# A change to a kernel

A Trainium2 kernel in raw Bass. Each change is traced through the code before it is run; then its result is given, and at the end why.

## The inputs

From the reference program:

~~~python
kernel_name = 'mk_gnn_ffn_d4_gnn_r16_c24d12'
~~~

The reference program's inputs, by name, type and shape:

~~~text
x: float32 [3125, 256]
src: int32 [53125]
dst: int32 [53125]
edge_attr_64: float32 [53125, 64]
edge_weight: float32 [53125]
L0_gnn_W: float32 [256, 256]
L0_gnn_b: float32 [256]
L0_gnn_a_src: float32 [1, 8, 32]
L0_gnn_a_trg: float32 [1, 8, 32]
L0_ffn_Wr: float32 [256, 8]
L0_ffn_br: float32 [8]
L0_ffn_W1: float32 [8, 256, 512]
L0_ffn_b1: float32 [8, 512]
L0_ffn_W2: float32 [8, 512, 256]
L0_ffn_b2: float32 [8, 256]
L0_ffn_gamma: float32 [256]
L0_ffn_beta: float32 [256]
L1_gnn_weight: float32 [256, 256]
L1_ffn_router_w1: float32 [256, 128]
L1_ffn_router_b1: float32 [128]
L1_ffn_router_w2: float32 [128, 6]
L1_ffn_router_b2: float32 [6]
L1_ffn_expert_w1: float32 [6, 256, 256]
L1_ffn_expert_b1: float32 [6, 256]
L1_ffn_expert_w2: float32 [6, 256, 256]
L1_ffn_expert_b2: float32 [6, 256]
L1_ffn_expert_w3: float32 [6, 256, 256]
L1_ffn_expert_b3: float32 [6, 256]
L2_gnn_W1: float32 [256, 256]
L2_gnn_b1: float32 [256]
L2_gnn_W2: float32 [256, 256]
L2_gnn_b2: float32 [256]
L2_gnn_W3: float32 [256, 256]
L2_gnn_b3: float32 [256]
L2_ffn_router_w: float32 [32, 256]
L2_ffn_router_b: float32 [32]
L2_ffn_W1: float32 [32, 256, 64]
L2_ffn_b1: float32 [32, 64]
L2_ffn_W2: float32 [32, 64, 256]
L2_ffn_b2: float32 [32, 256]
L3_gnn_W1: float32 [320, 256]
L3_gnn_b1: float32 [256]
L3_gnn_W2: float32 [256, 256]
L3_gnn_b2: float32 [256]
L3_gnn_Wg: float32 [320, 256]
L3_gnn_bg: float32 [256]
L3_gnn_gamma: float32 [256]
L3_gnn_beta: float32 [256]
L3_ffn_gamma: float32 [256]
L3_ffn_beta: float32 [256]
L3_ffn_Wr: float32 [256, 8]
L3_ffn_br: float32 [8]
L3_ffn_W1: float32 [8, 256, 512]
L3_ffn_b1: float32 [8, 512]
L3_ffn_W2: float32 [8, 512, 256]
L3_ffn_b2: float32 [8, 256]
~~~

## The kernel

This version passes the check below. Parts that the changes do not touch are left out, as marked.

~~~python
from contextlib import ExitStack
import concourse.bass as bass
from concourse import mybir
F32 = mybir.dt.float32
I32 = mybir.dt.int32
F32R = mybir.dt.float32r
ALU = mybir.AluOpType
ACT = mybir.ActivationFunctionType
X = mybir.AxisListType.X
RMAX = bass.bass_isa.ReduceOp.max
P = 128
NT = 25
# ... lines 13 to 18 left out
D = 256
KD = D // 128
RING = 5
# ... lines 22 to 44 left out
        self.sem = sem
        self.base = 0
    def at(self, n):
        return n + self.base
    def passed(self, n):
        self.base += n
class Signals:
    def __init__(self, sig):
        self.loaded = sig("loaded")
        self.chain = sig("chain")
        self.act_step = sig("act_step")
        self.pe_step = sig("pe_step")
        self.pool_step = sig("pool_step")
        self.gate_pool = sig("gate_pool")
        self.gate_act = sig("gate_act")
        self.gate_pe = sig("gate_pe")
        self.rows_ready = sig("rows_ready")
# ... lines 62 to 67 stand in the diff
        self.agg_ready = sig("agg_ready")
        self.added = sig("added")
        self.staged = sig("staged")
        self.tile_ready = sig("tile_ready")
        self.hid_ready = sig("hid_ready")
        self.hid_done = sig("hid_done")
        self.y_ready = sig("y_ready")
        self.y_done = sig("y_done")
        self.pre_ready = sig("pre_ready")
        self.relu_done = sig("relu_done")
        self.gpre_done = sig("gpre_done")
        self.gate_done = sig("gate_done")
        self.core_ready = sig("core_ready")
        self.msg_done = sig("msg_done")
# ... lines 82 to 99 left out
class Chain:
    def __init__(self, eng, steps):
        self.eng = eng
        self.steps = steps
        self.count = 0
    def mark(self, ins):
        self.count += 1
        ins.then_inc(self.steps.sem, 1)
    def wait(self):
        self.eng.wait_ge(self.steps.sem, self.steps.at(self.count))
# ... lines 110 to 116 left out
def rounds(eng, count, body):
    for i in range(count):
# ... lines 119 to 122 left out
def build_in(nc, io, out, ctx):
    def sb(name, shape, dt=F32, c=ctx):
        return c.enter_context(nc.sbuf_tensor(name, shape, dt))
    def sig(name):
        return Signal(ctx.enter_context(nc.semaphore(name)))
    TSMAX = max(2 * NT + 8, NT + 32) - 1
    xres = sb("xres", [P, NT, D])
# ... lines 130 to 141 left out
    small = sb("small", [P, 8, NT])
    ps = ctx.enter_context(nc.psum_tensor("ps", [128, 8, 512], F32))
# ... lines 144 to 197 left out
    def count_cells(dve):
# ... lines 199 to 208 left out
        nc.vector.tensor_tensor_scan(times_seen[:], again, ones[:, 0:1].to_broadcast([128, RUN]), 0.0, ALU.mult, ALU.add).then_inc(ch.sem, 1)
        nc.vector.tensor_tensor(found, found, trash, ALU.subtract).then_inc(ch.sem, 1)
# ... lines 211 to 228 left out
    def count_loops(dve, c0):
# ... lines 230 to 236 left out
        nc.vector.tensor_scalar(near, near, ROUND, float(CW + 1), ALU.subtract, ALU.mult).then_inc(ch.sem, 1)
# ... lines 238 to 246 left out
        def _(pool):
            count_edges(pool, many)
    def normalize(tag, src, gamma=None, beta=None, to_xn=False, to_featT=False, table=None, scale=None, add_to_x=False, count=0):
        with ExitStack() as c:
            gb = sb(tag + "_gb", [P, 2, D], F32, c) if gamma is not None else None
            mean2, diff, m2, var, sd, rstd, mean = (small[:, k, :] for k in range(7))
# ... lines 253 to 255 left out
            with nc.Block() as block:
# ... lines 257 to 259 left out
                def _(sp):
                    if gamma is not None:
                        sp.dma_start(gb[:, 0, :], gamma.partition_broadcast(P)).then_inc(g.loaded.sem, 16)
                        sp.dma_start(gb[:, 1, :], beta.partition_broadcast(P)).then_inc(g.loaded.sem, 16)
# ... lines 264 to 272 left out
                def _(dve):
# ... lines 274 to 280 left out
                    nc.vector.tensor_tensor(diff, stats[:, :, 1], stats[:, :, 4], ALU.subtract).then_inc(ch.sem, 1)
# ... lines 282 to 286 left out
                    nc.vector.scalar_tensor_tensor(var, var, D / 4.0, m2, ALU.mult, ALU.add).then_inc(g.pool_step.sem, 1)
                    dve.wait_ge(g.pool_step.sem, g.pool_step.at(1))
                    nc.vector.tensor_scalar(var, var, 1.0 / D, EPS, ALU.mult, ALU.add).then_inc(ch.sem, 1)
                    dve.wait_ge(g.act_step.sem, g.act_step.at(1))
                    nc.vector.reciprocal(rstd, sd).then_inc(g.pool_step.sem, 1)
                    dve.wait_ge(g.pool_step.sem, g.pool_step.at(2))
                    if scale is not None:
                        nc.vector.tensor_tensor(rstd, rstd, scale[:], ALU.mult).then_inc(g.pool_step.sem, 1)
                        dve.wait_ge(g.pool_step.sem, g.pool_step.at(3))
# ... lines 296 to 318 left out
                    def add_lot(i, first):
# ... lines 320 to 322 left out
                        for j in range(RING):
                            n = RING * i + j
                            nc.vector.tensor_scalar(stage[0:P, j, 0:D], src[:, bass.ds(n, 1), :].rearrange("p a d -> p (a d)"), mean[:, bass.ds(n, 1)],
                                                    rstd[:, bass.ds(n, 1)], ALU.subtract, ALU.mult).then_inc(ch.sem, 1)
                        lot = stage[0:P, :, 0:D]
                        for q, op in ((0, ALU.mult), (1, ALU.add)):
                            dve.wait_ge(ch.sem, ch.at(c0 + RING + q))
                            nc.vector.tensor_tensor(lot, lot, gb[:, q:q + 1, :].to_broadcast([P, RING, D]), op).then_inc(ch.sem, 1)
# ... lines 331 to 335 left out
                def _(act):
                    act.wait_ge(g.chain.sem, g.chain.at(PRE))
                    nc.scalar.activation(sd, var, ACT.Sqrt).then_inc(g.act_step.sem, 1)
                    def body(i, first):
                        for j in range(RING):
# ... lines 341 to 344 left out
                            if to_featT:
                                act.wait_ge(g.turned.sem, g.turned.at(n + 1))
                                nc.scalar.copy(featT[:, :, bass.ds(P * n, P)],
                                               ps[:, j, 0:KD * P].rearrange("p (k t) -> p k t", k=KD)).then_inc(g.evicted.sem, 1)
# ... lines 349 to 351 left out
                def _(pe):
                    def body(i, first):
                        for j in range(RING):
                            n = RING * i + j
                            pe.wait_ge(g.rows_ready.sem, g.rows_ready.at(n + 1))
                            if not first:
                                pe.wait_ge(g.evicted.sem, g.evicted.at(n - RING + 1))
# ... lines 359 to 375 left out
    NLOT = NT // RING
    def lot_of(i):
        return range(RING * i, RING * (i + 1))
    def moments(chain, i, src):
        lot = slice(RING * i, RING * (i + 1))
# ... lines 381 to 383 left out
        chain.wait()
        chain.mark(nc.vector.tensor_tensor(diff, stats[:, lot, 1], stats[:, lot, 4], ALU.subtract))
        chain.mark(nc.vector.tensor_tensor(m2, stats[:, lot, 2], stats[:, lot, 5], ALU.add))
        chain.wait()
        chain.mark(nc.vector.scalar_tensor_tensor(var, diff, D / 4.0, diff, ALU.mult, ALU.mult))
        chain.mark(nc.vector.scalar_tensor_tensor(mean, diff, -0.5, stats[:, lot, 1], ALU.mult, ALU.add))
        chain.wait()
        nc.vector.tensor_tensor(var, var, m2, ALU.add).then_inc(g.var_ready.sem, 1)
    def deviation(act, i, done, twice=False):
        lot = slice(RING * i, RING * (i + 1))
        grow, plus = ((1.0 + EPS) / D, eps2) if twice else (1.0 / D, eps1)
        act.wait_ge(g.var_ready.sem, g.var_ready.at(done + 1))
        nc.scalar.activation(small[:, 4, lot], small[:, 0, lot], ACT.Sqrt, bias=plus[:], scale=grow).then_inc(g.sd_ready.sem, 1)
    def scales(dve, chain, i, done, offset=True, by=None):
        lot = slice(RING * i, RING * (i + 1))
        mean, sd, rstd, nb = (small[:, k, lot] for k in range(3, 7))
        dve.wait_ge(g.sd_ready.sem, g.sd_ready.at(done + 1))
        chain.mark(nc.vector.reciprocal(rstd, sd))
        chain.wait()
        if by is not None:
            chain.mark(nc.vector.tensor_tensor(rstd, rstd, by[:, lot], ALU.mult))
            chain.wait()
        if offset:
            nc.vector.scalar_tensor_tensor(nb, mean, -1.0, rstd, ALU.mult, ALU.mult).then_inc(g.scaled.sem, 1)
    def row_of(act, t, src, lots_done):
        if t % RING == 0:
            act.wait_ge(g.scaled.sem, g.scaled.at(lots_done + 1))
        nc.scalar.activation(xn[:, t, :], src(t), ACT.Identity, bias=small[:, 6, t:t + 1], scale=small[:, 5, t:t + 1]).then_inc(g.xn_copied.sem, 1)
# ... lines 412 to 415 left out
    def turn_row(pe, t, bank):
        pe.wait_ge(g.xn_copied.sem, g.xn_copied.at(t + 1))
        if t >= 2:
            pe.wait_ge(g.evicted.sem, g.evicted.at(t - 1))
# ... lines 420 to 422 left out
    def turned_row(act, t, bank):
        act.wait_ge(g.turned.sem, g.turned.at(t + 1))
        nc.scalar.copy(featT[:, :, P * t:P * (t + 1)], ps[:, bank + t % 2, 0:KD * 128].rearrange("p (k t) -> p k t", k=KD)).then_inc(g.evicted.sem, 1)
# ... lines 426 to 518 left out
    def begin(hst, own, shift, top, zeros, sums):
# ... lines 520 to 526 left out
        mean2, diff, m2, var, sd, rstd, mean = (small[:, k, :] for k in range(7))
        with ExitStack() as c:
# ... lines 529 to 534 left out
            part = sb("part", [128, 2], F32, c)
# ... lines 536 to 545 left out
            count = [0]
# ... lines 547 to 576 left out
                    def mark(ins):
                        count[0] += 1
                        ins.then_inc(ch.sem, 1)
                        return count[0]
# ... lines 581 to 608 left out
                    at["runs"] = mark(nc.vector.tensor_copy(run_f[:], run_i[:]))
# ... lines 610 to 697 left out
                    sp.wait_ge(g.chain.sem, g.chain.at(at["runs"]))
# ... lines 699 to 753 left out
    def att_pass(own, hst, shift, top, sums, zeros):
        LOTS = AL
        with ExitStack() as c:
            R = LOTS * ER
# ... lines 758 to 775 left out
                def _(pool):
                    gathers(pool, t_att, rows, R, g.msg_done)
# ... lines 778 to 956 left out
                def _(pool):
                    gathers(pool, table, rows, GR, g.agg_ready)
# ... lines 959 to 972 left out
                def _(act):
                    for l in range(NL):
                        if l >= KEPT:
                            act.wait_ge(slot_stored[l % KEPT].sem, slot_stored[l % KEPT].at(16 * (l // KEPT)))
                        act.wait_ge(g.pre_ready.sem, g.pre_ready.at(2 * l + 2))
                        nc.scalar.copy(kept[:, l % KEPT], ps[:, AB:AB + 2, :]).then_inc(g.hid_done.sem, 1)
# ... lines 979 to 1047 left out
                def _(pool):
                    nc.gpsimd.partition_all_reduce(top[:, 1, 0:1], top[:, 0, 0:1], EC, RMAX).then_inc(g.pool_step.sem, 1)
                @block.vector
                def _(dve):
                    nc.vector.tensor_tensor(flat(own), flat(own), flat(shift), ALU.subtract).then_inc(g.chain.sem, 1)
                @block.scalar
                def _(act):
                    act.wait_ge(g.chain.sem, g.chain.at(1))
                    nc.scalar.activation(flat(own), flat(own), ACT.Exp)
                    act.wait_ge(g.pool_step.sem, g.pool_step.at(1))
                    nc.scalar.activation(flat(shift), flat(shift), ACT.Exp, bias=top[0:P, 1, 0:1], scale=-1.0).then_inc(g.act_step.sem, 1)
                @block.vector
                def _(dve):
                    dve.wait_ge(g.act_step.sem, g.act_step.at(1))
                    nc.vector.scalar_tensor_tensor(flat(shift), flat(shift), 1e-10, flat(own), ALU.mult, ALU.add)
# ... lines 1063 to 1066 left out
                def _(dve):
                    nc.vector.tensor_scalar(deg[:, 1, :], deg[:, 0, :], 1.0, None, ALU.add).then_inc(g.chain.sem, 1)
                    dve.wait_ge(g.act_step.sem, g.act_step.at(1))
                    nc.vector.reciprocal(dinv[:], deg[:, 0, :]).then_inc(g.chain.sem, 1)
                @block.scalar
                def _(act):
                    act.wait_ge(g.chain.sem, g.chain.at(1))
                    nc.scalar.activation(deg[:, 0, :], deg[:, 1, :], ACT.Sqrt).then_inc(g.act_step.sem, 1)
            g.chain.passed(2), g.act_step.passed(1)
    def finish_sums(rw1, rb1, rw2, rb2, rh, L, E, many):
        RH = 128
        AB, ABANKS, ZB, HB, LB = 0, 3, 3, 5, 7
# ... lines 1079 to 1084 left out
                def _(pool):
                    count_edges(pool, many)
                @block.sync
                def _(sp):
                    sp.dma_start(w[:], halves(io["L1_gnn_weight"])).then_inc(g.loaded.sem, 16)
                    sp.dma_start(rw1[:], halves(io["L1_ffn_router_w1"])).then_inc(g.loaded.sem, 16)
                    sp.dma_start(rw2[:], io["L1_ffn_router_w2"]).then_inc(g.loaded.sem, 16)
                    sp.dma_start(rb2[:], io["L1_ffn_router_b2"].partition_broadcast(P)).then_inc(g.loaded.sem, 16)
                    with nc.allow_non_contiguous_dma(reason="128 numbers"):
                        sp.dma_start(rb1[:], io["L1_ffn_router_b1"].rearrange("(p a) -> p a", a=1)).then_inc(g.loaded.sem, 16)
                    store_rows(sp)
# ... lines 1096 to 1166 left out
    def convolutions():
        LAYERS = 3
        NQ = len(QUARTERS)
# ... lines 1170 to 1172 left out
        with ExitStack() as c:
# ... lines 1174 to 1185 left out
            def part(q, half):
# ... lines 1187 to 1207 left out
            with nc.Block() as block:
                @block.gpsimd
                def _(pool):
                    nc.gpsimd.iota(featT[:, 0, 0:N], [[1, N]], base=0, channel_multiplier=0, allow_small_or_imprecise_dtypes=True).then_inc(g.pool_step.sem, 1)
                    for l, q, s, n in all_halves():
                        pool.wait_ge(g.high_kept.sem, g.high_kept.at(n + 1))
                        nc.gpsimd.tensor_tensor(low[:, n % HR, :], source(l)[:, s, :], high[:, n % HR, :].bitcast(F32), ALU.subtract).then_inc(g.low_kept.sem, 1)
# ... lines 1215 to 1234 left out
                def _(pe):
# ... lines 1236 to 1274 left out
                    def weigh(l, q, i):
                        n = tile_number(l, q, i)
                        pe.wait_ge(g.loaded.sem, g.loaded.at(32 * (l + 1)))
                        pe.wait_ge(g.evicted.sem, g.evicted.at(4 * (NQ * l + q + 1)))
# ... lines 1279 to 1284 left out
                    for l in range(LAYERS):
                        for q in range(NQ):
                            before = (l, q - 1) if q > 0 else (l - 1, NQ - 1)
# ... lines 1288 to 1316 left out
                def _(dve):
                    def shared_low(l):
                        dve.wait_ge(g.shared_kept.sem, g.shared_kept.at(2 * l + 1))
                        nc.vector.tensor_tensor(shared[:, 1, :], ps[:, 4, 0:D], shared[:, 0, :].bitcast(F32), ALU.subtract).then_inc(g.shared_kept.sem, 1)
                    def keep(l, q):
                        c0 = QUARTERS[q][0] * P
                        dve.wait_ge(g.closed.sem, g.closed.at(NQ * l + q + 1))
                        for k in range(KD):
                            for half in range(2):
                                at = part(q, half)
                                nc.vector.tensor_copy(featT[:, k, c0 + at.start:c0 + at.stop], ps[:, bank(q, k, half), 0:at.stop - at.start]).then_inc(g.evicted.sem, 1)
                    dve.wait_ge(g.pool_step.sem, g.pool_step.at(1))
# ... lines 1329 to 1331 left out
                    for l in range(LAYERS):
                        shared_low(l)
                        for q, (t0, nt) in enumerate(QUARTERS):
                            keep(l, q)
                            for i in range(nt):
# ... lines 1337 to 1346 left out
                                else:
                                    nc.vector.tensor_tensor(xres[:, t, :], xres[:, t, :], h[:, n % 4, :], ALU.add).then_inc(g.chain.sem, 1)
        for n, sem in enumerate(wload):
# ... lines 1350 to 1365 left out
    def collect_and_project(place, gated):
        with ExitStack() as c:
# ... lines 1368 to 1371 left out
            ZB, HB, HBANKS = 0, 2, 6
            NL = 4
            with nc.Block() as block:
                @block.gpsimd
                def _(pool):
                    for t in range(NT):
                        nc.gpsimd.indirect_dma_start(out=y[:, t // RING, t % RING, :], out_offset=None, in_=t_slot,
                                                     in_offset=bass.IndirectOffsetOnAxis(ap=place[:, 0, t:t + 1], axis=0)).then_inc(gath[t // RING].sem, 16)
                @block.sync
                def _(sp):
# ... lines 1382 to 1390 left out
                    for j in range(RING):
                        sp.wait_ge(store[j].sem, store[j].at(16 * NLOT))
                @block.tensor
                def _(pe):
                    def project(t):
                        pe.wait_ge(g.evicted.sem, g.evicted.at(t + 1))
# ... lines 1397 to 1408 left out
                def _(dve):
# ... lines 1410 to 1415 left out
                    for i in range(NLOT):
                        dve.wait_ge(gath[i].sem, gath[i].at(16 * RING))
                        for j, t in enumerate(lot_of(i)):
                            nc.vector.scalar_tensor_tensor(xres[:, t, :], y[:, i % YR, j, :], 0.0, xres[:, t, :], ALU.max, ALU.add).then_inc(g.used.sem, 1)
# ... lines 1420 to 1426 left out
                        scales(dve, chain, i, i)
                    for t in range(RING * (NLOT - 2), NT):
                        biased(t)
                    marked.append(chain.count)
                @block.scalar
                def _(act):
                    for i in range(NLOT):
                        deviation(act, i, i)
                        for t in lot_of(i):
                            row_of(act, t, lambda t: xres[:, t, :], i)
                            if t >= 1:
                                turned_row(act, t - 1, ZB)
                    turned_row(act, NT - 1, ZB)
        g.chain.passed(marked.pop()), g.loaded.passed(16 * NL), g.used.passed(NT), g.hid_done.passed(NT), g.hid_ready.passed(NT)
        g.xn_copied.passed(NT), g.turned.passed(NT), g.evicted.passed(NT), g.var_ready.passed(NLOT), g.sd_ready.passed(NLOT), g.scaled.passed(NLOT)
        for s in store:
            s.passed(16 * NLOT)
        for i in range(NLOT):
            gath[i].passed(16 * RING)
    def edge_gated(gated, gb, gcol, bcol, wr, br):
        w1g, w2, b2, eaT = gated
        GE = 2 * ER
        with ExitStack() as c:
# ... lines 1450 to 1472 left out
            with nc.Block() as block:
                @block.gpsimd
                def _(pool):
                    def offset(n):
# ... lines 1477 to 1481 left out
                        nc.gpsimd.tensor_tensor(xres[:, t, :], xres[:, t, :], gb[:, 1, :], ALU.add)
                    for n in range(NCH):
# ... lines 1484 to 1495 left out
                        offset(n)
                @block.sync
                def _(sp):
# ... lines 1499 to 1502 left out
                    sp.dma_start(gb[:, 1, :], io["L3_gnn_beta"].partition_broadcast(P)).then_inc(g.experts_in.sem, 16)
                    sp.dma_start(gb[:, 0, :], io["L3_gnn_gamma"].partition_broadcast(P)).then_inc(g.experts_in.sem, 16)
# ... lines 1505 to 1509 left out
                    for l in range(ER, NL):
                        sp.wait_ge(g.pre_ready.sem, g.pre_ready.at(2 * (l - ER) + 2))
                        attributes_in(sp, eaT, l, 1)
                        sp.wait_ge(g.msg_done.sem, g.msg_done.at(2 * (ER * (l - ER) + 1) + 2))
                        early_products_in(l)
                @block.tensor
                def _(pe):
# ... lines 1517 to 1523 left out
                    def turn_pre(n, i, j, first):
# ... lines 1525 to 1527 left out
                        mm.then_inc(g.tile_ready.sem, 1)
# ... lines 1529 to 1533 left out
                    def agg(n, i, j, first):
                        pe.wait_ge(g.msg_done.sem, g.msg_done.at(2 * n + 2))
# ... lines 1536 to 1542 left out
                def _(act):
                    def relu(n, i, j, first):
                        act.wait_ge(g.tile_ready.sem, g.tile_ready.at(n + 1))
# ... lines 1546 to 1562 left out
                def _(dve):
# ... lines 1564 to 1566 left out
                    def gpre(n, i, j, first):
# ... lines 1568 to 1571 left out
                        if not first:
                            dve.wait_ge(g.msg_done.sem, g.msg_done.at(2 * (n - GE + 1)))
# ... lines 1574 to 1576 left out
                    def biased(n, i, j, first):
# ... lines 1578 to 1580 left out
                        nc.vector.tensor_tensor(msg[:, j, :], ps[:, j, 0:D], b2[:], ALU.add).then_inc(g.msg_done.sem, 1)
                    def gated(n, i, j, first):
                        s = j
                        dve.wait_ge(g.msg_done.sem, g.msg_done.at(2 * n + 1))
                        dve.wait_ge(g.gate_done.sem, g.gate_done.at(n + 1))
                        nc.vector.tensor_tensor(msg[:, s, :], msg[:, s, :], pre_of(n)[:, D:2 * D], ALU.mult).then_inc(g.msg_done.sem, 1)
# ... lines 1587 to 1590 left out
                        dve.wait_ge(g.agg_ready.sem, g.agg_ready.at(n + 1))
                        dve.wait_ge(g.added.sem, g.added.at(n + 1))
                        f = featT[:, :, bass.ds(b, EC)]
                        nc.vector.tensor_tensor(f, f, ps[:, j, 0:KD * EC].rearrange("p (k t) -> p k t", k=KD), ALU.add).then_inc(g.added.sem, 1)
                    steps(dve, NCH, GE, [(1, biased), (4, gpre), (1, gated), (0, add)])
        for j in range(2 * GE):
            gath[j].passed(16 * (NCH // 2 // GE))
        attributes_passed()
        for j in range(ER):
            early_in[j].passed(16 * ((NL - j + ER - 1) // ER))
        gated_w_in.passed(16 * GATED_WEIGHTS), g.experts_in.passed(16 * NF), g.added.passed(1 + NCH), g.msg_done.passed(2 * NCH)
        for s in (g.tile_ready, g.relu_done, g.gate_done, g.core_ready, g.agg_ready):
            s.passed(NCH)
        g.pre_ready.passed(NCH // 2), g.gpre_done.passed(NCH // 2)
# ... lines 1605 to 1612 stand in the diff
                    store_rows(sp)
                @block.tensor
                def _(pe):
                    def sums_back(t):
                        if t >= RING:
                            pe.wait_ge(g.msg_done.sem, g.msg_done.at(t - RING + 1))
                        for k in range(KD):
                            mm = nc.tensor.transpose(ps[:, t % RING, k * 128:(k + 1) * 128], featT[:, k, P * t:P * (t + 1)], ident[:])
                        mm.then_inc(g.tile_ready.sem, 1)
                    def logits(t):
                        pe.wait_ge(g.evicted.sem, g.evicted.at(t + 1))
                        for k in range(KD):
                            mm = nc.tensor.matmul(ps[:, LB, E * t:E * (t + 1)], featT[:, k, P * t:P * (t + 1)], wr[:, k, :], start=(k == 0), stop=(k == KD - 1))
                        return mm
                    for t in range(2 * RING):
                        sums_back(t)
                    for t in range(NT):
                        turn_row(pe, t, ZB)
                        if t + 2 * RING < NT:
                            sums_back(t + 2 * RING)
                        if t >= 1:
                            logits(t - 1)
                    logits(NT - 1).then_inc(g.y_ready.sem, 1)
# ... lines 1636 to 1656 stand in the diff
                @block.scalar
                def _(act):
                    def turned_rows(t):
                        act.wait_ge(g.turned.sem, g.turned.at(t + 1))
# ... lines 1661 to 1680 stand in the diff
        marks = []
        t3 = lambda k: work[:, k * T * E:(k + 1) * T * E].rearrange("p (t e) -> p t e", e=E)
        v2 = lambda k: work[:, 6 * T * E + (k - 6) * T:6 * T * E + (k - 5) * T]
        bc = lambda ap: ap.unsqueeze(2).to_broadcast([P, T, E])
        ie = iota[:, 0:E].unsqueeze(1).to_broadcast([P, T, E])
        with nc.Block() as block:
            count = [0]
            if many:
                meanwhile(block, many)
            @block.vector
            def _(dve):
                def link(ins):
                    count[0] += 1
                    ins.then_inc(ch.sem, 1)
                    dve.wait_ge(ch.sem, ch.at(count[0]))
                def exp_of(ap):
                    marks.append((count[0], ap))
                    dve.wait_ge(g.act_step.sem, g.act_step.at(len(marks)))
                def softmax(a):
                    link(nc.vector.tensor_reduce(v2(6), a, X, ALU.max))
                    link(nc.vector.tensor_tensor(a, a, bc(v2(6)), ALU.subtract))
# ... lines 1702 to 1719 left out
                for k in range(picks):
# ... lines 1721 to 1730 left out
                    if k + 1 < picks:
                        link(nc.vector.tensor_scalar(t3(1), t3(2 + k), -3e38, None, ALU.mult))
                        link(nc.vector.tensor_tensor(t3(4), t3(2 + k), a, ALU.mult))
                        link(nc.vector.tensor_tensor(a, a, t3(4), ALU.subtract))
                        link(nc.vector.tensor_tensor(a, a, t3(1), ALU.add))
                if picks == 2:
                    link(nc.vector.tensor_tensor(v2(9), v2(9), v2(8), ALU.subtract))
# ... lines 1738 to 1744 left out
            def _(act):
                for at, ap in marks:
                    act.wait_ge(ch.sem, ch.at(at))
                    nc.scalar.activation(ap, ap, ACT.Exp).then_inc(g.act_step.sem, 1)
        ch.passed(count[0]), g.act_step.passed(len(marks))
    def norm_route(w, bias, L, E):
# ... lines 1751 to 1753 left out
        with nc.Block() as block:
            @block.sync
            def _(sp):
                sp.dma_start(w, halves(io["L2_ffn_router_w"])).then_inc(g.loaded.sem, 16)
                sp.dma_start(bias, io["L2_ffn_router_b"].partition_broadcast(P)).then_inc(g.loaded.sem, 16)
                store_rows(sp)
            @block.tensor
            def _(pe):
                def unread(columns):
                    nc.tensor.matmul(ps[:, UB, 0:columns], ident[:], xres[:, 0:2, :].rearrange("p t d -> p (t d)")[:, 0:columns], start=True, stop=True)
# ... lines 1764 to 1766 left out
                def logits(t):
                    pe.wait_ge(g.evicted.sem, g.evicted.at(t + 1))
# ... lines 1769 to 1779 left out
            def _(dve):
                chain = Chain(dve, g.chain)
                moments(chain, 0, lambda t: xres[:, t, :])
                for i in range(NLOT):
                    if i + 1 < NLOT:
                        moments(chain, i + 1, lambda t: xres[:, t, :])
                    scales(dve, chain, i, i, offset=False)
                    for t in lot_of(i):
                        nc.vector.tensor_scalar(xn[:, t, :], xres[:, t, :], small[:, 3, t:t + 1], small[:, 5, t:t + 1], ALU.subtract, ALU.mult).then_inc(g.xn_copied.sem, 1)
                dve.wait_ge(g.y_ready.sem, g.y_ready.at(1))
                for b in range(banks):
                    ts = slice(b * per_bank, min(NT, (b + 1) * per_bank))
                    n = ts.stop - ts.start
                    nc.vector.tensor_tensor(L[:, ts, :], ps[0:P, LB + b, 0:n * E].rearrange("p (t e) -> p t e", e=E),
                                            bias.unsqueeze(1).to_broadcast([P, n, E]), ALU.add)
                marked.append(chain.count)
            @block.scalar
            def _(act):
                deviation(act, 0, 0)
                for i in range(NLOT):
                    if i + 1 < NLOT:
                        deviation(act, i + 1, i + 1)
                    for t in lot_of(i):
                        turned_row(act, t, ZB)
        g.chain.passed(marked.pop()), g.loaded.passed(32), g.y_ready.passed(1)
        g.xn_copied.passed(NT), g.turned.passed(NT), g.evicted.passed(NT), g.var_ready.passed(NLOT), g.sd_ready.passed(NLOT)
    def two_experts(w1, b1, w2, bias, acc):
# ... lines 1807 to 1809 left out
        with ExitStack() as c:
            hid = sb("f0_hid", [128, E, F, BT * P], F32, c)
            gb = sb("f0_gb", [P, 2, D], F32, c)
# ... lines 1813 to 1818 left out
            def var_number(b, second):
                return made.index((b, second)) + 1
            rooted = [p for b in range(LAST + 1) for p in ([(b - 2, 1)] if b >= 2 else []) + ([(b - 1, 0)] if b >= 1 else [])]
            rooted += [(LAST - 1, 1), (LAST, 0), (LAST, 1)]
            def sd_number(b, second):
                return rooted.index((b, second)) + 1
            with nc.Block() as block:
                meanwhile(block, TWO_COUNTS)
                @block.sync
                def _(sp):
                    sp.dma_start(gb[:, 0, :], io["L0_ffn_gamma"].partition_broadcast(P)).then_inc(g.loaded.sem, 16)
                    sp.dma_start(gb[:, 1, :], io["L0_ffn_beta"].partition_broadcast(P)).then_inc(g.loaded.sem, 16)
                    store_rows(sp)
                    for j in range(RING):
                        sp.wait_ge(store[j].sem, store[j].at(16 * NLOT))
# ... lines 1834 to 1860 left out
                def _(act):
                    def spread(number):
                        b, second = number // 2, number % 2
                        act.wait_ge(g.var_ready.sem, g.var_ready.at(var_number(b, second)))
                        nc.scalar.activation(small[:, 4, lot(b)], small[:, 0, lot(b)], ACT.Sqrt, bias=eps1[:], scale=1.0 / D).then_inc(g.sd_ready.sem, 1)
                    def rows(b):
                        act.wait_ge(g.scaled.sem, g.scaled.at(b + 1))
                        for t in tiles_of(b):
                            nc.scalar.activation(xn[:, t, :], xres[:, t, :], ACT.Identity, bias=small[:, 6, t:t + 1], scale=small[:, 5, t:t + 1]).then_inc(g.xn_copied.sem, 1)
# ... lines 1870 to 1888 left out
                def _(dve):
                    chain = Chain(dve, g.chain)
                    dve.wait_ge(g.loaded.sem, g.loaded.at(32))
                    def moments_of(b, src):
# ... lines 1893 to 1895 left out
                        chain.wait()
                        chain.mark(nc.vector.tensor_tensor(diff, stats[:, lot(b), 1], stats[:, lot(b), 4], ALU.subtract))
                        chain.mark(nc.vector.tensor_tensor(m2, stats[:, lot(b), 2], stats[:, lot(b), 5], ALU.add))
                        chain.wait()
                        chain.mark(nc.vector.scalar_tensor_tensor(var, diff, D / 4.0, diff, ALU.mult, ALU.mult))
                        chain.mark(nc.vector.scalar_tensor_tensor(mean, diff, -0.5, stats[:, lot(b), 1], ALU.mult, ALU.add))
                        chain.wait()
                        nc.vector.tensor_tensor(var, var, m2, ALU.add).then_inc(g.var_ready.sem, 1)
                    def reciprocals(b, second):
                        dve.wait_ge(g.sd_ready.sem, g.sd_ready.at(sd_number(b, second)))
                        chain.mark(nc.vector.reciprocal(small[:, 5, lot(b)], small[:, 4, lot(b)]))
                        chain.wait()
                    def prepared(b):
# ... lines 1909 to 1911 left out
                        chain.wait()
# ... lines 1913 to 1918 left out
                    def residual(b):
# ... lines 1920 to 1922 left out
                        chain.wait()
                        for j, t in enumerate(tiles_of(b)):
                            chain.mark(nc.vector.scalar_tensor_tensor(xres[:, t, :], scaled[:, j, :], small[:, 5, t:t + 1], xres[:, t, :], ALU.mult, ALU.add))
                        chain.wait()
                        moments_of(b, xres)
                    def offsets(b):
                        reciprocals(b, 1)
                        nc.vector.scalar_tensor_tensor(small[:, 6, lot(b)], small[:, 3, lot(b)], -1.0, small[:, 5, lot(b)], ALU.mult, ALU.mult).then_inc(g.scaled.sem, 1)
# ... lines 1931 to 1948 left out
    def dispatch(tag, E, picks, work, take_row, put_row, expert, leads, TS, loads, many=0, place=None, wake=0):
# ... lines 1950 to 1952 left out
        with ExitStack() as c:
# ... lines 1954 to 1959 left out
            before = running.rearrange("p e t -> p t e")
# ... lines 1961 to 1980 left out
            count = [0]
            with nc.Block() as block:
                @block.sync
                def _(sp):
                    with nc.allow_non_contiguous_dma(reason="bias columns"):
                        for d, s in loads:
                            sp.dma_start(d, s).then_inc(g.experts_in.sem, 16)
                    for s in store:
                        sp.wait_ge(s.sem, s.at(16 * NLOT))
                @block.gpsimd
                def _(pool):
                    nc.gpsimd.memset(whole(CUTS), 1.0).then_inc(g.cut_marks.sem, 1)
                    pool.wait_ge(g.cut_marks.sem, g.cut_marks.at(1))
                    nc.gpsimd.memset(cmp[:, :, 0:1], 0.0).then_inc(g.cut_marks.sem, 1)
                    count_edges(pool, many)
                @block.scalar
                def _(act):
                    for q, lot in enumerate(lots):
                        act.wait_ge(g.tile_found.sem, g.tile_found.at(q + 1))
                        for m in lot:
                            nc.scalar.activation(by_tile_hot[:, m, :], by_tile_hot[:, m, :].bitcast(F32), ACT.Identity, scale=flat(ids)[:, m:m + 1]).then_inc(g.numbered.sem, 1)
# ... lines 2002 to 2019 left out
                def _(dve):
                    def link(ins):
                        count[0] += 1
                        ins.then_inc(g.chain.sem, 1)
                        dve.wait_ge(g.chain.sem, g.chain.at(count[0]))
# ... lines 2025 to 2084 left out
    def expert_tiles(E, TS, take_row, put_row, expert, leads, LD, hidden, last, every=0, affine=None, wake=0):
        stays = put_row is None
        NH = len(hidden)
        R = 4
# ... lines 2089 to 2109 left out
        TB = lambda j: j % 2
        HB = lambda l, j: 2 + 2 * l + j % 2
# ... lines 2112 to 2114 left out
        with nc.Block() as block:
# ... lines 2116 to 2139 left out
            def _(sp):
                def weights_in(l):
                    expert_of = tile_experts(sp, nc.sync, l)
                    def f(n, i, j, first):
                        e = expert_of(n, j)
                        if not (first and j < R):
                            sp.wait_ge(product[l].sem, product[l].at(n - R + 1))
                        sp.dma_start(w[l][:, j % R], hidden[l][1][bass.ds(e, 1)].rearrange("e (k p) f -> p (e k) f", p=128)).then_inc(wload[R * l + j % R].sem, 16)
                    return f
                steps(sp, TS, RI, [(leads[l], weights_in(l)) for l in range(NH)])
# ... lines 2150 to 2191 left out
            def _(act):
# ... lines 2193 to 2197 left out
                def rectify(l):
                    wide, column, func = hidden[l][0], hidden[l][2], hidden[l][3]
                    expert_of = tile_experts(act, nc.scalar, l)
                    def f(n, i, j, first):
# ... lines 2202 to 2205 left out
                        for q in range(0, wide, 128):
                            m = min(128, wide - q)
                            done = nc.scalar.activation(inT[l + 1][0:m, j % R, q // 128, :], ps[0:m, HB(l, j), q:q + P], func, bias=column(e, q // 128)[0:m])
# ... lines 2209 to 2218 left out
            def _(dve):
                dve.wait_ge(g.experts_in.sem, g.experts_in.at(16 * LD))
                def scale_in(n, i, j, first):
# ... lines 2222 to 2224 left out
                    for k in range(KD):
                        done = nc.vector.tensor_scalar(inT[0][:, j % R, k, :], ps[:, TB(j), k * P:(k + 1) * P], affine[0][:, k:k + 1], affine[1][:, k:k + 1], ALU.mult, ALU.add)
                    done.then_inc(g.evicted.sem, 1)
                def rectify(l):
                    wide, column = hidden[l][0], hidden[l][2]
                    expert_of = tile_experts(dve, nc.vector, l)
                    def f(n, i, j, first):
# ... lines 2232 to 2235 left out
                        for q in range(0, wide, 128):
                            m = min(128, wide - q)
                            done = nc.vector.tensor_scalar(inT[l + 1][0:m, j % R, q // 128, :], ps[0:m, HB(l, j), q:q + P], column(e, q // 128)[0:m], 0.0, ALU.add, ALU.max)
# ... lines 2239 to 2279 left out
            def _(sp):
                load_back(sp, y, 2)
                for i in range(NLOT):
                    sp.wait_ge(g.used.sem, g.used.at(2 * RING * (i + 1)))
                    sp.dma_start(result[i * RING * P:(i + 1) * RING * P, :].rearrange("(t p) d -> p t d", p=P), xres[:, RING * i:RING * (i + 1), :]).then_inc(g.loaded.sem, 16)
                sp.wait_ge(g.loaded.sem, g.loaded.at(16 * NLOT))
            @block.vector
            def _(dve):
                for i in range(NLOT):
                    add_back(dve, i, y, pw)
# ... lines 2290 to 2295 left out
                def _(pool):
                    count_edges(pool, RUN)
                @block.sync
                def _(sp):
                    load_back(sp, y, 2)
                @block.vector
                def _(dve):
                    chain = Chain(dve, g.chain)
                    for i in range(NLOT):
                        add_back(dve, i, y, pw)
                        dve.wait_ge(g.used.sem, g.used.at(2 * RING * (i + 1)))
                        moments(chain, i, lambda t: xres[:, t, :])
                        scales(dve, chain, i, i, by=dinv)
                    marked.append(chain.count)
                @block.scalar
                def _(act):
                    for i in range(NLOT):
                        deviation(act, i, i)
                        for t in lot_of(i):
                            row_of(act, t, lambda t: xres[:, t, :], i)
# ... lines 2316 to 2337 left out
                def _(sp):
                    sp.dma_start(wr[:], halves(io["L0_ffn_Wr"])).then_inc(g.loaded.sem, 16)
                    sp.dma_start(br[:], io["L0_ffn_br"].partition_broadcast(P)).then_inc(g.loaded.sem, 16)
                @block.vector
                def _(dve):
                    nc.vector.tensor_reduce(mean[:, :, P:P + 1], featT[:, :, 0:REAL], X, ALU.add).then_inc(g.chain.sem, 1)
                    wait_chain(dve, 1)
                    nc.vector.tensor_scalar(mean[:, :, P:P + 1], mean[:, :, P:P + 1], 1.0 / REAL, None, ALU.mult).then_inc(g.chain.sem, 1)
                    wait_chain(dve, 2)
                    nc.vector.tensor_copy(mean[:, :, 0:P], mean[:, :, P:P + 1].to_broadcast([128, KD, P])).then_inc(g.chain.sem, 1)
                    dve.wait_ge(g.turned.sem, g.turned.at(1))
                    nc.vector.tensor_tensor(L[:, 0, :], ps[0:P, 0, 0:E], br[:], ALU.add).then_inc(g.chain.sem, 1)
                @block.tensor
                def _(pe):
                    pe.wait_ge(g.loaded.sem, g.loaded.at(32))
                    pe.wait_ge(g.chain.sem, g.chain.at(3))
                    for k in range(KD):
                        mm = nc.tensor.matmul(ps[0:P, 0, 0:E], mean[:, k, 0:P], wr[:, k, :], start=(k == 0), stop=(k == KD - 1))
                    mm.then_inc(g.turned.sem, 1)
# ... lines 2357 to 2361 left out
                def _(sp):
                    for j in range(2):
                        r = nc.sync.value_load(pick[0:1, j:j + 1], min_val=0, max_val=E - 1)
                        sp.dma_start(w1[:, j], io["L0_ffn_W1"][bass.ds(r, 1)].rearrange("e (k p) f -> p (e k) f", p=128)).then_inc(wload[j].sem, 16)
                        sp.dma_start(w2[:, j], io["L0_ffn_W2"][bass.ds(r, 1)].rearrange("e (k p) f -> p (e k) f", p=128)).then_inc(wload[j].sem, 16)
                        sp.dma_start(b1rows[:, j, :], io["L0_ffn_b1"][bass.ds(r, 1)].rearrange("e (f p) -> (e f) p", p=128)).then_inc(wload[j].sem, 16)
                        sp.dma_start(b2[:, j, :], io["L0_ffn_b2"][bass.ds(r, 1)].rearrange("e d -> (e d)").partition_broadcast(P)).then_inc(wload[j].sem, 16)
                @block.tensor
                def _(pe):
                    for j in range(2):
                        pe.wait_ge(wload[j].sem, wload[j].at(64))
                        mm = nc.tensor.transpose(ps[:, 0, 4 * j:4 * j + 4], b1rows[:, j, :], ident[0:4, 0:4])
                    mm.then_inc(g.turned.sem, 1)
                @block.vector
                def _(dve):
                    dve.wait_ge(g.turned.sem, g.turned.at(1))
                    nc.vector.tensor_copy(b1[:].rearrange("p e f -> p (e f)"), ps[:, 0, 0:8])
                    nc.vector.tensor_scalar(bias[:], b2[:, 0, :], pw[:, 0, :], None, ALU.mult).then_inc(g.chain.sem, 1)
                    wait_chain(dve, 1)
                    nc.vector.scalar_tensor_tensor(bias[:], b2[:, 1, :], pw[:, 1, :], bias[:], ALU.mult, ALU.add)
                    for j in range(2):
                        nc.vector.tensor_scalar(w2[:, j], w2[:, j], pw[:, j, :], None, ALU.mult)
# ... lines 2384 to 2448 left out
    def ffn3(gated):
        E, H = 8, 512
        TS = 2 * NT + E - 1
        with ExitStack() as c:
# ... lines 2453 to 2456 left out
            gb = sb("f3_gb", [P, 2, D], F32, c)
# ... lines 2458 to 2542 left out
~~~

## The check

Each version is built for the chip and then run in the instruction-level simulator with its race detector on. The run must end, and the outputs must be finite and agree with the reference within bounds. A version can fail by a data race, a semaphore race, a deadlock, NaN or inf, wrong values, a read of memory that it has not written, or a refusal by the build. The simulator fills memory that was never written with NaN and refuses most reads of bytes that still belong to an earlier tile.

## Change 1, to the kernel above

~~~diff
--- before.py
+++ after.py
@@ -62,6 +62,7 @@
         self.turned = sig("turned")
         self.evicted = sig("evicted")
         self.xn_copied = sig("xn_copied")
+        self.updated = sig("updated")
         self.stored = sig("stored")
         self.used = sig("used")
         self.one_hot = sig("one_hot")
@@ -1605,8 +1606,16 @@
         g.act_step.passed(NCH // ER), g.one_hot.passed(NCH // ER)
     def finish_gated(gb, gcol, bcol, wr, br, L, E):
         with ExitStack() as c:
-            part = sb("fg_part", [P, RING, D], F32, c)
+            part = sb("fg_part", [P, 2, RING, D], F32, c)
             ZB, LB = 5, 7
+            FIRST, SECOND = 0, 1
+            order = [(0, FIRST)]
+            for i in range(1, NLOT):
+                order += [(i, FIRST), (i - 1, SECOND)]
+            order.append((NLOT - 1, SECOND))
+            first_scaled = []
+            def before(i, which):
+                return order.index((i, which))
             with nc.Block() as block:
                 @block.sync
                 def _(sp):
@@ -1636,21 +1645,23 @@
                 @block.vector
                 def _(dve):
                     chain = Chain(dve, g.chain)
+                    def second_moments(i):
+                        dve.wait_ge(g.updated.sem, g.updated.at(RING * (i + 1)))
+                        moments(chain, i, lambda t: xres[:, t, :])
                     for i in range(NLOT):
-                        lot = lot_of(i)
                         dve.wait_ge(g.tile_ready.sem, g.tile_ready.at(RING * (i + 1)))
                         moments(chain, i, lambda t: ps[:, t % RING, 0:D])
-                        if i > 0:
-                            scales(dve, chain, i - 1, 2 * i - 1)
-                        for j, t in enumerate(lot):
-                            nc.vector.scalar_tensor_tensor(part[:, j, :], ps[:, j, 0:D], small[:, 3, t:t + 1], gb[:, 0, :], ALU.subtract, ALU.mult).then_inc(g.msg_done.sem, 1)
-                        scales(dve, chain, i, 2 * i, offset=False)
-                        dve.wait_ge(g.msg_done.sem, g.msg_done.at(RING * (i + 1)))
-                        for j, t in enumerate(lot):
-                            chain.mark(nc.vector.scalar_tensor_tensor(xres[:, t, :], part[:, j, :], small[:, 5, t:t + 1], xres[:, t, :], ALU.mult, ALU.add))
-                        chain.wait()
-                        moments(chain, i, lambda t: xres[:, t, :])
-                    scales(dve, chain, NLOT - 1, 2 * NLOT - 1)
+                        if i >= 2:
+                            scales(dve, chain, i - 2, before(i - 2, SECOND))
+                        for j, t in enumerate(lot_of(i)):
+                            nc.vector.scalar_tensor_tensor(part[:, i % 2, j, :], ps[:, j, 0:D], small[:, 3, t:t + 1], gb[:, 0, :], ALU.subtract, ALU.mult).then_inc(g.msg_done.sem, 1)
+                        scales(dve, chain, i, before(i, FIRST), offset=False)
+                        first_scaled.append(chain.count)
+                        if i >= 1:
+                            second_moments(i - 1)
+                    scales(dve, chain, NLOT - 2, before(NLOT - 2, SECOND))
+                    second_moments(NLOT - 1)
+                    scales(dve, chain, NLOT - 1, before(NLOT - 1, SECOND))
                     dve.wait_ge(g.y_ready.sem, g.y_ready.at(1))
                     nc.vector.tensor_tensor(L, ps[:, LB, 0:NT * E].rearrange("p (t e) -> p t e", e=E), br.unsqueeze(1).to_broadcast([P, NT, E]), ALU.add)
                     marked.append(chain.count)
@@ -1661,20 +1672,25 @@
                         for k in range(KD):
                             last = nc.scalar.activation(featT[:, k, P * t:P * (t + 1)], ps[:, ZB + t % 2, k * 128:(k + 1) * 128], ACT.Identity, bias=bcol[:, k:k + 1], scale=gcol[:, k:k + 1])
                         last.then_inc(g.evicted.sem, 1)
-                    deviation(act, 0, 0)
-                    deviation(act, 0, 1, twice=True)
+                    done = 0
                     for i in range(NLOT):
-                        if i + 1 < NLOT:
-                            deviation(act, i + 1, 2 * i + 2)
+                        while done <= before(min(i + 2, NLOT - 1), FIRST) or done <= before(i, SECOND):
+                            deviation(act, order[done][0], done, twice=order[done][1] == SECOND)
+                            done += 1
                         for t in lot_of(i):
                             row_of(act, t, lambda t: xres[:, t, :], i)
                             if t >= 1:
                                 turned_rows(t - 1)
-                        if i + 1 < NLOT:
-                            deviation(act, i + 1, 2 * i + 3, twice=True)
                     turned_rows(NT - 1)
+                @block.gpsimd
+                def _(pool):
+                    for i in range(NLOT):
+                        pool.wait_ge(g.chain.sem, g.chain.at(first_scaled[i]))
+                        pool.wait_ge(g.msg_done.sem, g.msg_done.at(RING * (i + 1)))
+                        for j, t in enumerate(lot_of(i)):
+                            nc.gpsimd.scalar_tensor_tensor(xres[:, t, :], part[:, i % 2, j, :], small[:, 5, t:t + 1], xres[:, t, :], ALU.mult, ALU.add).then_inc(g.updated.sem, 1)
         g.chain.passed(marked.pop())
-        g.msg_done.passed(NT), g.tile_ready.passed(NT), g.evicted.passed(NT)
+        g.msg_done.passed(NT), g.tile_ready.passed(NT), g.evicted.passed(NT), g.updated.passed(NT)
         g.xn_copied.passed(NT), g.turned.passed(NT), g.y_ready.passed(1), g.var_ready.passed(2 * NLOT), g.sd_ready.passed(2 * NLOT), g.scaled.passed(NLOT)
     def choose(L, T, E, softmaxes, picks, work, load_scale=None, index_out=None, pw=None, many=0):
         ch = g.chain
~~~

### Trace

1. The diff, hunk by hunk.
- Signals: a new semaphore `updated`.
- `finish_gated` head: `part` grows from [P, RING, D] to [P, 2, RING, D]. New host-side names are `FIRST`, `SECOND`, `order`, `first_scaled` and `before`.
- Vector block: the second moments are delayed by one lot, and the offset-making `scales` now comes two trips after its lot's own trip. The xres update, the `msg_done` wait and the `chain.wait()` before the second moments are removed. `part` is indexed by `i % 2`.
- Scalar block: `deviation` calls follow `order` through `done`.
- New gpsimd block: it writes `xres` from `part`, `small[:, 5]` and `xres`, and increments `updated`.
- Tail: `g.updated.passed(NT)`.
- The tensor block is untouched.

2. Constants: NT = 25, RING = 5, NLOT = 5. `order` comes out as 0F, 1F, 0S, 2F, 1S, 3F, 2S, 4F, 3S, 4S, positions 0 to 9. Vector issues moments 0F (trip 0), 1F and 0S (trip 1), 2F and 1S (trip 2), 3F and 2S (trip 3), 4F and 3S (trip 4), then 4S. This is the same sequence, so `var_ready` at `done + 1` names the right lot. Ten increments match `passed(2 * NLOT)`.

3. Scalar loop. i=0: `done` runs while it is <= before(2, FIRST) = 3, so positions 0 to 3 are issued. i=1: limit 5, positions 4 and 5. i=2: limit 7, positions 6 and 7. i=3: max(7, 8), position 8. i=4: position 9. Each `scales` wait has its number: trip 0 waits on sd_ready 1, trip 1 on 2, and trip 2 on 3 for 0S and 4 for 2F. Numbering is consistent.

4. Operands of the new gpsimd instruction: `part`, `small[:, 5, t:t + 1]` and `xres` are all SBUF tensors, fp32. GpSimd cannot touch PSUM, and no operand here is in PSUM. The Trainium skill does not say whether this particular two-operator form exists on that engine; nothing printed refuses it. The host list `first_scaled` is filled in the vector body, which is written before the gpsimd body, just as `marked` is filled and later popped. Its five entries serve i = 0 to 4.

5. Space: `part` goes from 5 * 256 * 4 = 5120 to 10240 bytes per partition. The total cannot be formed from the printed lines, and growth is 5 KiB.

6. Can vector overwrite `part[:, i % 2]` while gpsimd still reads it? Trip 2 rewrites slot 0, last read by gpsimd for lot 0. Trip 1 ended with `second_moments(0)`, whose line is `dve.wait_ge(g.updated.sem, g.updated.at(RING * (i + 1)))`, value 5. Trip 4 likewise follows the wait for 15 in trip 3, which covers lot 2. The slots are safe.

7. Does gpsimd see finished `part` and rstd? It waits for `first_scaled[i]`, the chain count after the reciprocal, and for `msg_done` RING * (i + 1). The chain count includes the reciprocal of that lot, marked in `scales`. Both producers are covered by waits.

8. rstd, mean and var of a lot are rewritten by the second pass. `second_moments(i)` waits on `updated`, so gpsimd has finished reading `small[:, 5]`, and through its `msg_done` wait the vector reads of `small[:, 3]` are also over. The var cell was read by deviation F, and `scales` F waited on `sd_ready` before that point. Deviation S rewrites sd only after `var_ready` S, and the first reciprocal was already waited for by `chain.wait()`. The removed `msg_done` wait is thus replaced by a path through `updated`.

9. `xres` readers: `row_of` reads lot i after `scaled` i + 1, made after second_moments(i), hence after `updated`. What the hidden part of `store_rows` reads is not printed. Each xres tile is written once by gpsimd, and nothing else printed in the block writes it.

10. Progress is next, since the first `scaled` increment moved. Who feeds vector's `tile_ready`? Only `sums_back` increments it, one per tile, by `mm.then_inc(g.tile_ready.sem, 1)`. The tensor queue first runs `for t in range(2 * RING): sums_back(t)`, tiles 0 to 9. Tiles 5 to 9 wait on `msg_done` 1 to 5. Vector trip 0 needs `tile_ready` 5, does its moments, then its five `part` instructions, with no ACT dependency before them. So `msg_done` reaches 5 and `tile_ready` reaches 10.

11. Tensor then enters `for t in range(NT)` at t=0: `turn_row(pe, 0, ZB)` is first, with `pe.wait_ge(g.xn_copied.sem, g.xn_copied.at(t + 1))`, value 1. `sums_back(10)` stands after it in the same queue. Until `xn_copied` reaches 1, `tile_ready` stays at 10.

12. Who raises `xn_copied` to 1? `row_of` for t=0 on the scalar engine, which first waits `g.scaled.at(lots_done + 1)` = 1. No other printed instruction in this block increments `xn_copied`. In this block `scaled` is incremented only in `scales` with `offset=True`.

13. Vector by hand. Trip 0: `scales(..., offset=False)`, nothing on `scaled`; `i >= 1` is false. Trip 1: wait `tile_ready` 10 (met), moments 1F, `if i >= 2` false, part slot 1, scales 1F with `offset=False`, then `second_moments(0)` waits on `updated` 5, which gpsimd supplies, and makes var_ready 3. `scaled` is still 0. Trip 2: first line `dve.wait_ge(g.tile_ready.sem, g.tile_ready.at(RING * (i + 1)))` asks for 15. The first offset-making call, `scales(dve, chain, i - 2, before(i - 2, SECOND))`, comes after that wait and after moments 2F.

14. Is the cycle real? Vector waits for `tile_ready` 15, which tensor makes only with sums_back(10) to (14), queued after turn_row(0) to (4). turn_row(0) waits for `xn_copied` 1, which scalar makes only after `scaled` 1, which vector makes only after `tile_ready` 15. Before the change, trip 1 called `scales(dve, chain, i - 1, 2 * i - 1)` after needing only `tile_ready` 10, so a lead of 2 * RING tiles sufficed. The delay is now two trips, and the lead is unchanged.

15. Could something slip past? TensorE's reorder window only pulls weight loads ahead; matmuls stay in program order, and the wait on `xn_copied` belongs to turn_row(0), ahead of the transposes that would raise `tile_ready`. Scalar is no escape either: it issues deviations 0, 1 and 2, then reaches position 3 (2F), which waits on `var_ready` 4, made by moments 2F behind the same `tile_ready` 15. So scalar stops even before `row_of`, itself dependent on the stuck vector queue. Gpsimd also stops, at lot 2. The circle holds on every schedule.

16. Weighing. The `part` slots, the statistics cells and the `order` numbering are consistent, and no unordered access was found in the printed lines. The cycle among vector (`tile_ready` 15), tensor (`xn_copied` 1) and scalar is certain, with values 10 and 0 reached and never exceeded. A build refusal over the gpsimd form or space stays a small possibility. The forecast is a hang in `finish_gated`.

Verdict before the run: it deadlocks (chance of passing: 2 in 100).

### Result

The version was refused by the build.

~~~text
ValueError: I-59767: Engine Pool is invalid for TensorScalarPtr instruction. Must be DVE. A scalar_tensor_tensor runs only on the Vector engine (DVE), and the compiler refuses the program. Use nc.vector.scalar_tensor_tensor
  line 2511, in last_layers: ffn3(gated)
  line 2483, in ffn3: finish_gated(gb, gcol, bcol, wr[:], br[:], L[:], E)
  line 1685, in finish_gated: @block.gpsimd
  line 1691, in _: nc.gpsimd.scalar_tensor_tensor(xres[:, t, :], part[:, i % 2, j, :], small[:, 5, t:t + 1], xres[:, t, :], ALU.mult, ALU.add).then_inc(g.updated.sem, 1)
~~~

## Trying a fix

The build refuses the new `nc.gpsimd.scalar_tensor_tensor`: its form is TensorScalarPtr, which Pool may not run. The change moved the xres update there from `nc.vector`. Pool can do it as two `tensor_tensor` instructions, a product with `small[:, 5, t:t + 1]` broadcast over D, then a sum. The sum reads what the product wrote, so a Pool wait must stand between them. Both count on `updated`: RING products then RING sums, 2 * RING per lot and 2 * NT in all. The refusal also hid the cycle of steps 12 to 14: vector trip 2 wants `tile_ready` 15 before the first `scaled`, while tensor makes only 2 * RING tiles beforehand. A lead of 3 * RING supplies it; `sums_back(14)` needs `msg_done` 10, from trip 1.

~~~diff
--- before.py
+++ after.py
@@ -1634,10 +1634,10 @@
                             mm = nc.tensor.matmul(ps[:, LB, E * t:E * (t + 1)], featT[:, k, P * t:P * (t + 1)], wr[:, k, :], start=(k == 0), stop=(k == KD - 1))
                         return mm
-                    for t in range(2 * RING):
+                    for t in range(3 * RING):
                         sums_back(t)
                     for t in range(NT):
                         turn_row(pe, t, ZB)
-                        if t + 2 * RING < NT:
-                            sums_back(t + 2 * RING)
+                        if t + 3 * RING < NT:
+                            sums_back(t + 3 * RING)
                         if t >= 1:
                             logits(t - 1)
@@ -1647,5 +1647,5 @@
                     chain = Chain(dve, g.chain)
                     def second_moments(i):
-                        dve.wait_ge(g.updated.sem, g.updated.at(RING * (i + 1)))
+                        dve.wait_ge(g.updated.sem, g.updated.at(2 * RING * (i + 1)))
                         moments(chain, i, lambda t: xres[:, t, :])
                     for i in range(NLOT):
@@ -1689,7 +1689,10 @@
                         pool.wait_ge(g.msg_done.sem, g.msg_done.at(RING * (i + 1)))
                         for j, t in enumerate(lot_of(i)):
-                            nc.gpsimd.scalar_tensor_tensor(xres[:, t, :], part[:, i % 2, j, :], small[:, 5, t:t + 1], xres[:, t, :], ALU.mult, ALU.add).then_inc(g.updated.sem, 1)
+                            nc.gpsimd.tensor_tensor(part[:, i % 2, j, :], part[:, i % 2, j, :], small[:, 5, t:t + 1].to_broadcast([P, D]), ALU.mult).then_inc(g.updated.sem, 1)
+                        pool.wait_ge(g.updated.sem, g.updated.at(RING * (2 * i + 1)))
+                        for j, t in enumerate(lot_of(i)):
+                            nc.gpsimd.tensor_tensor(xres[:, t, :], part[:, i % 2, j, :], xres[:, t, :], ALU.add).then_inc(g.updated.sem, 1)
         g.chain.passed(marked.pop())
-        g.msg_done.passed(NT), g.tile_ready.passed(NT), g.evicted.passed(NT), g.updated.passed(NT)
+        g.msg_done.passed(NT), g.tile_ready.passed(NT), g.evicted.passed(NT), g.updated.passed(2 * NT)
         g.xn_copied.passed(NT), g.turned.passed(NT), g.y_ready.passed(1), g.var_ready.passed(2 * NLOT), g.sd_ready.passed(2 * NLOT), g.scaled.passed(NLOT)
     def choose(L, T, E, softmaxes, picks, work, load_scale=None, index_out=None, pw=None, many=0):
~~~

Pool now runs only `tensor_tensor`, a form it already runs in this kernel. With 15 tiles made first, trip 2 reaches `scaled` 1, and tiles 15 to 19 then need only lot 0's rows and `msg_done` 11 to 15, already supplied by trip 2. PSUM still has five banks guarded by `msg_done`. The remaining risks are the broadcast operand on Pool and the left-out lines of `moments` and `store_rows`; the build had already passed the allocation of `part`. A pass is likely. Chance of passing: 85 in 100.

The patched version passed the check.

The run confirms that the build accepts the broadcast product and the sum on Pool, and that the `2 * RING` counts hold; the patched version was not run on a chip. The patch cures the refusal and keeps the update on Pool, giving up the single fused instruction for two per tile. Its added Pool wait orders a real dependence. The lead of `3 * RING` was not tested alone, so no run proves it was needed.

## Why change 1 failed

The rule is the build's: this two-operator form belongs to the Vector engine alone. Before the change the same multiply and add stood inside `chain.mark(...)` on `nc.vector`, and that queue is what made them legal.

A second rule, from the code and not shown by any run, concerns progress: the tiles made before tensor's first `turn_row` must cover every trip that vector starts before its first increment of `scaled`.

On a chip. The build refuses this version, so no program exists and nothing reaches a chip.

The trace in hindsight. Step 4 went wrong. It said "nothing printed refuses it", so silence was taken as permission, and step 16 kept the refusal as only "a small possibility". Every printed `scalar_tensor_tensor` of the passing kernel is on `nc.vector`, while the printed elementwise arithmetic on Pool, in `convolutions` and `edge_gated`, uses `nc.gpsimd.tensor_tensor`. That contrast, and the move across engines, should have made the build the first suspect.

The cycle in steps 10 to 15 recounts correctly, but it was never run by itself. The patched version does not have it, since its longer lead lets `tile_ready` reach 15 before `turn_row(pe, 0, ZB)`.

To carry over. When a change moves an instruction such as `scalar_tensor_tensor` from `nc.vector` to `nc.gpsimd`, settle first whether that engine has the instruction, because a refusal by the build precedes any hang. Treat the absence of any such use on that engine in the passing code as an open risk.
